# A change to a kernel

A Trainium2 kernel in Tile. Each change is traced through the code before it is run; then its result is given, and at the end why.

## The inputs

The reference program's inputs, by name, type and shape:

~~~text
L0_attn_a_x: float32 [8, 1024, 256]
L0_attn_a_delta_W: float32 [256, 256]
L0_attn_a_delta_b: float32 [256]
L0_attn_a_B_W: float32 [16, 256]
L0_attn_a_B_b: float32 [16]
L0_attn_a_C_W: float32 [16, 256]
L0_attn_a_C_b: float32 [16]
L0_attn_a_A_log: float32 [256, 16]
L0_attn_a_dt_bias: float32 [256]
L0_attn_a_tau: float32 [16]
L0_attn_a_Wi_W: float32 [16, 256]
L0_attn_a_Wi_b: float32 [16]
L0_attn_a_Wr_W: float32 [16, 16]
L0_attn_a_sel_W: float32 [256, 16]
L0_attn_a_sel_b: float32 [256]
L0_attn_a_h0: float32 [1, 16]
L0_attn_b_Wq: float32 [256, 256]
L0_attn_b_Wk: float32 [256, 256]
L0_attn_b_Wv: float32 [256, 256]
L0_attn_b_Wf: float32 [16, 256]
L0_attn_b_Wg1: float32 [16, 256]
L0_attn_b_Wg2: float32 [256, 16]
L0_attn_b_ln_w: float32 [256]
L0_attn_b_Wo: float32 [256, 256]
L0_ffn_Wr: float32 [256, 8]
L0_ffn_W1: float32 [8, 256, 1024]
L0_ffn_W2: float32 [8, 1024, 256]
~~~

## The kernel

This version passes the check below. Parts that the changes do not touch are left out, as marked.

~~~python
from contextlib import ExitStack
from itertools import chain
import concourse.bass as bass
import concourse.tile as tile
from concourse import mybir
from concourse.masks import make_identity
from concourse._compat import with_exitstack
F32 = mybir.dt.float32
F32R = mybir.dt.float32r
BF16 = mybir.dt.bfloat16
I32 = mybir.dt.int32
AF = mybir.ActivationFunctionType
ALU = mybir.AluOpType
AX = mybir.AxisListType
PSUM = bass.MemoryType.PSUM
DRAM = bass.MemoryType.DRAM
IOA = bass.IndirectOffsetOnAxis
P = 128
D = 256
L = 1024
NJ = L // P
NS = 16
# ... lines 23 to 25 left out
C_M, C_R, C_P, C_ID = 256, 257, 258, 259
EPS = 1e-5
BIG = 16384.0
def drain(gen):
    for _ in gen:
        pass
class Builder:
    def __init__(self, ctx, tc, aps, out):
        self.ctx, self.tc, self.nc = ctx, tc, tc.nc
        self.a = aps
        self.out = out
        self.x = aps["x"]
        self.NB = self.x.shape[0]
# ... lines 39 to 49 stand in the diff
        self.ident = T("ident", [P, P])
        make_identity(nc, self.ident)
        self.mhalf = T("mhalf", [P, NJ])
        nc.vector.memset(self.mhalf, -0.5)
        self.ones = T("ones", [P, P])
        nc.vector.memset(self.ones, 1.0)
        self.onesb = T("onesb", [P, P], BF16)
        nc.vector.memset(self.onesb, 1.0)
        self.trib = T("trib", [P, P], BF16)
        nc.vector.memset(self.trib, 1.0)
        nc.gpsimd.affine_select(
            self.trib, self.trib, pattern=[[1, P]], compare_op=ALU.is_ge,
            fill=0.0, base=0, channel_multiplier=-1,
# ... lines 63 to 67 left out
        nc.vector.tensor_scalar(self.tokbig, self.tokbig, BIG, None, ALU.add)
# ... lines 69 to 84 left out
        for i in range(2):
            self.disp.append(dr.tile([NE * self.CAP, RW], F32, name=f"disp{i}", tag=f"disp{i}"))
        self.x2 = dr.tile([self.NTOK, D], F32, name="x2", tag="x2")
        self.xres = dr.tile([self.NTOK, D], F32, name="xres", tag="xres")
        self.cdram = dr.tile([NB, NS, L], F32, name="cdram", tag="cdram")
# ... lines 90 to 101 left out
    def scatter(self, dst, nrows, idx, src, group):
        nc, tc = self.nc, self.tc
        s = nc.gpsimd.indirect_dma_start(
            dst, IOA(idx, 0), src, None, bounds_check=nrows - 1, oob_is_err=False
        )
        tc.declare_no_dep(s.ins, group=group, reason="each scatter writes rows of its own")
        tc.add_to_no_dep_group(group, s.ins)
    def ln_stats(self, pool, x3, tag, n=NJ):
        nc = self.nc
        st = pool.tile([P, n, 6], F32, name=f"st_{tag}", tag=f"st_{tag}")
        mv = pool.tile([P, n, 2], F32, name=f"mv_{tag}", tag=f"mv_{tag}")
        rs = pool.tile([P, n], F32, name=f"rs_{tag}", tag=f"rs_{tag}")
        nb = pool.tile([P, n], F32, name=f"nb_{tag}", tag=f"nb_{tag}")
        for j in range(n):
            nc.vector.bn_stats(st[:, j, :], x3[:, j, 0:D])
            if j % 4 == 3:
                yield
        for j in range(n):
            nc.vector.bn_aggr(mv[:, j, :], st[:, j, :])
        nc.vector.tensor_scalar(rs, mv[:, :, 1], EPS, None, ALU.add)
        nc.vector.tensor_scalar(nb, mv[:, :, 0], -1.0, None, ALU.mult)
        nc.gpsimd.tensor_tensor(rs, rs, self.mhalf[:, 0:n], ALU.pow)
        nc.gpsimd.tensor_tensor(nb, nb, rs, ALU.mult)
        yield
        return nb, rs
    def ssm_pools(self):
        tc = self.tc
        s = self.ssm_ctx = ExitStack()
        self.ssm_c = s.enter_context(tc.tile_pool(name="ssm_c", bufs=1))
        self.p1 = s.enter_context(tc.tile_pool(name="ssm_1", bufs=1))
        self.p2 = s.enter_context(tc.tile_pool(name="ssm_2", bufs=2))
        self.p3 = s.enter_context(tc.tile_pool(name="ssm_3", bufs=3))
        self.psu = s.enter_context(tc.tile_pool(name="ps_u", bufs=3, space=PSUM))
        self.psy = s.enter_context(tc.tile_pool(name="ps_y", bufs=1, space=PSUM))
        self.psm = s.enter_context(tc.tile_pool(name="ps_m", bufs=1, space=PSUM))
    def ssm_setup(self):
        nc, a = self.nc, self.a
# ... lines 139 to 163 stand in the diff
        self.mask = T("mask", [P, 2, NS])
        self.invA = T("invA", [P, 2, NS])
        nc.scalar.activation(amag, al, AF.Exp)
        nc.vector.tensor_scalar(self.negA, amag, -1.0, None, ALU.mult)
        nc.vector.tensor_scalar(self.mask, amag, 1e-6, None, ALU.is_lt)
        nc.vector.tensor_scalar(amag, amag, 1e-6, None, ALU.max)
        nc.vector.reciprocal(amag, amag)
        nc.vector.scalar_tensor_tensor(self.invA, self.mask, 1.0, amag, ALU.subtract, ALU.mult)
        self.dbias = T("dbias", [P, 2])
        nc.vector.tensor_tensor(self.dbias, db, dtb, ALU.add)
        self.diag = T("diag", [P, 2 * NS, P])
        mcnt = T("mcnt", [P, 1])
        nc.vector.tensor_reduce(mcnt, self.mask, AX.XY, ALU.add)
        mp = self.psm.tile([P, 512], F32, name="mp", tag="m")
        nc.tensor.matmul(mp[0:1, 0:1], mcnt, self.ones[:, 0:1], start=True, stop=True)
        self.mflag = T("mflag", [1, 1], I32)
        nc.vector.tensor_copy(self.mflag, mp[0:1, 0:1])
        rp = self.psm.tile([P, 512], F32, name="rp", tag="m")
        nc.tensor.matmul(rp[:NS, 0:1], wrT, self.h0, start=True, stop=True)
        self.cellb = T("cellb", [NS, 1])
        nc.vector.tensor_tensor(self.cellb, rp[:NS, 0:1], wib, ALU.add)
        nc.vector.tensor_scalar(self.cellb, self.cellb, 2.0, None, ALU.mult)
        self.rtau = T("rtau", [NS, 1])
        nc.vector.tensor_scalar(self.rtau, tau, 0.1, 10.0, ALU.max, ALU.min)
        nc.vector.reciprocal(self.rtau, self.rtau)
        nc.vector.tensor_scalar(self.rtau, self.rtau, 0.1, None, ALU.mult)
    def set_diag(self, col):
        for i in range(2 * NS):
# ... lines 192 to 229 stand in the diff
        cp = psm.tile([P, 512], F32, name=f"cp{b}", tag="m")
        for k in range(2):
            nc.tensor.matmul(cp[:NS, 0:1], self.wiT[:, k, :], gc[:, k : k + 1], start=(k == 0), stop=(k == 1))
        nh = p2.tile([NS, 1], F32, name=f"nh{b}", tag="nh")
        nc.scalar.activation(nh, cp[:NS, 0:1], AF.Exp, bias=self.cellb, scale=2.0)
        nc.vector.tensor_scalar(nh, nh, 1.0, None, ALU.add)
        nc.vector.reciprocal(nh, nh)
        nc.vector.tensor_scalar(nh, nh, -2.0, 1.0, ALU.mult, ALU.add)
        nc.vector.tensor_tensor(nh, nh, self.h0, ALU.subtract)
        nc.vector.scalar_tensor_tensor(nh, nh, self.rtau, self.h0, ALU.mult, ALU.add)
        yield
        sp = psm.tile([P, 512], F32, name=f"sp{b}", tag="m")
        for k in range(2):
            nc.tensor.matmul(sp[:, k : k + 1], self.selT[:, k * P : (k + 1) * P], nh, start=True, stop=True)
        sel = p2.tile([P, 2], F32, name=f"sel{b}", tag="sel")
        nc.vector.tensor_tensor(sel, sp[:, 0:2], self.selb, ALU.add)
        nc.scalar.activation(sel, sel, AF.Exp, scale=-1.0)
        nc.vector.tensor_scalar(sel, sel, 1.0, None, ALU.add)
        nc.vector.reciprocal(sel, sel)
        S["sel"] = sel
        yield
        dw = p1.tile([P, 2, D], F32, name=f"dw{b}", tag="dw")
        bc = p1.tile([P, 2, 2 * NS], F32, name=f"bc{b}", tag="bc")
# ... lines 253 to 288 stand in the diff
                        start=(k == 0), stop=(k == 1),
# ... lines 290 to 299 stand in the diff
            nc.gpsimd.tensor_tensor(dl[:, e, :], dl[:, e, :], l1[:, e, :], ALU.add)
            nc.scalar.activation(l1[:, e, :], w[:, e, :], AF.Identity, bias=1.0)
            yield
# ... lines 303 to 312 stand in the diff
            for g in list(bg):
                if next(g, self) is self:
                    bg.remove(g)
        def ld_c(b, n):
            cbcs[b, n] = p3.tile([P, L], F32, name=f"cbc{b}_{n}", tag="cbc", bufs=4)
            nc.sync.dma_start(cbcs[b, n], self.cdram[b, n].partition_broadcast(P))
        def mk_u(b, n, js):
            S = SS[b]
            if (b, n) not in uts:
                uts[b, n] = p2.tile([P, NJ, D], F32, name=f"ut{b}_{n}", tag="ut")
            for j in js:
                nc.scalar.activation(
                    uts[b, n][:, j, :], S["xn"][:, j, :], AF.Copy, scale=S["bt"][:, j, n : n + 1]
                )
        def mk_a(b, n, dh):
            av = avs[b, n, dh] = p3.tile([P, L], F32, name=f"a{b}_{n}_{dh}", tag="av", bufs=4)
            nc.scalar.activation(av, SS[b]["dl"][:, dh, :], AF.Exp, scale=self.negA[:, dh, n : n + 1])
        def mk_t(b, n, dh, hf):
            u = us[b, n, dh, hf] = self.psu.tile([P, 512], F32, name=f"u{b}_{n}_{dh}_{hf}", tag="u")
            for q in range(4):
                nc.tensor.transpose(
                    u[:, q * P : (q + 1) * P], uts[b, n][:, hf * 4 + q, dh * P : (dh + 1) * P], self.ident
                )
        def mk_y(b, n, dh, hf):
            if (b, dh) not in ys:
                ys[b, dh] = self.psy.tile([P, L], F32, name=f"y{b}_{dh}", tag=f"y{dh}")
            c0 = hf * 512
            nc.tensor.matmul(
                ys[b, dh][:, c0 : c0 + 512], self.diag[:, dh * NS + n, :], hvs[b, n, dh][:, c0 : c0 + 512],
                start=(n == 0), stop=(n == NS - 1),
            )
            if hf == 1:
                del hvs[b, n, dh]
                if n == NS - 1:
                    S = SS[b]
                    if dh == 0:
                        S["yT"] = p1.tile([P, 2, L], F32, name=f"yT{b}", tag="w")
                    nc.scalar.activation(
                        S["yT"][:, dh, :], ys.pop((b, dh)), AF.Copy, scale=S["sel"][:, dh : dh + 1]
                    )
                    if dh == 1:
                        bg.append(finish(b, SS.pop(b)))
        def scan_half(b, n, dh, hf):
            av, hv, u = avs[b, n, dh], hvs[b, n, dh], us.pop((b, n, dh, hf))
            c0 = hf * 512
            if masked:
                nc.vector.tensor_tensor(u, SS[b]["dl"][:, dh, c0 : c0 + 512], u, ALU.mult)
            else:
                nc.vector.scalar_tensor_tensor(u, av[:, c0 : c0 + 512], -1.0, u, ALU.add, ALU.mult)
            nc.vector.tensor_tensor_scan(
# ... lines 363 to 371 stand in the diff
        mk_t(*units[0], 1)
        LAG = 4
        NU = len(units)
        for i in range(NU + LAG):
            if i < NU:
                b, n, dh = units[i]
                if n == 0 and dh == 0:
# ... lines 379 to 385 stand in the diff
                    ld_c(b + 1, 1)
                if i + 2 - dh < NU:
                    nx = units[i + 2 - dh]
                    mk_u(nx[0], nx[1], range(4 * dh, 4 * dh + 4))
                if i + 2 < NU:
                    mk_a(*units[i + 2])
            for hf in range(2):
                if i + 1 < NU:
                    mk_t(*units[i + 1], hf)
                if i >= LAG:
                    mk_y(*units[i - LAG], hf)
            if i < NU:
                hvs[b, n, dh] = p3.tile([P, L], F32, name=f"h{b}_{n}_{dh}", tag="hv", bufs=7)
                for hf in range(2):
                    scan_half(b, n, dh, hf)
                nc.gpsimd.tensor_tensor(hvs[b, n, dh], hvs[b, n, dh], cbcs[b, n], ALU.mult)
                avs.pop((b, n, dh))
# ... lines 403 to 405 left out
    def ssm_out(self, b, S, masked, then):
        nc = self.nc
        yT = S["yT"]
        rows = self.p2.tile([P, NJ, RW], F32, name=f"rows{b}", tag="rows")
        xres = self.xres[b * L : (b + 1) * L, :].rearrange("(j p) d -> p j d", p=P)
        nc.sync.dma_start(rows[:, :, 0:D], (self.x[b] if masked else self.xres[b * L : (b + 1) * L, :]).rearrange("(j p) d -> p j d", p=P))
        for q in range(4):
            tp = self.psm.tile([P, 512], F32, name=f"yt{b}_{q}", tag="m")
            for i in range(2):
                for dh in range(2):
                    j = 2 * q + i
                    nc.tensor.transpose(
                        tp[:, i * D + dh * P : i * D + (dh + 1) * P], yT[:, dh, j * P : (j + 1) * P], self.ident
                    )
            nc.vector.tensor_tensor(
                rows[:, 2 * q : 2 * q + 2, 0:D], tp.rearrange("p (i d) -> p i d", d=D),
                rows[:, 2 * q : 2 * q + 2, 0:D], ALU.add,
            )
            yield
        if masked:
            nc.sync.dma_start(xres, rows[:, :, 0:D])
        elif self.stop == "x1":
            nc.sync.dma_start(self.out[b * L : (b + 1) * L, :].rearrange("(j p) d -> p j d", p=P), rows[:, :, 0:D])
        if not masked:
            yield from self.router(b, rows, 0, self.x2, self.p2, self.psm, "m")
    def router(self, b, rows, i, dst, pool, psm, tag):
        nc = self.nc
        NT = NJ
        disp, base = self.disp[i], self.bases[i]
        nb, rs = yield from self.ln_stats(pool, rows, "r")
        eng = nc.vector if b == self.NB - 1 else nc.gpsimd
        lgs = pool.tile([P, NT, NE], F32, name=f"lgs{i}_{b}", tag="r_lgs")
        for qt in range(4):
            j0 = 2 * qt
            t = pool.tile([P, 2, D], F32, name=f"t{i}_{b}_{qt}", tag="rt", bufs=1)
            for q in range(2):
                j = j0 + q
                eng.tensor_scalar(
                    t[:, q, :], rows[:, j, 0:D], rs[:, j : j + 1], nb[:, j : j + 1], ALU.mult, ALU.add
                )
            yield
            tT = pool.tile([P, 2, 256], F32, name=f"tT{i}_{b}_{qt}", tag="rt2", bufs=1)
            tp = psm.tile([P, 512], F32, name=f"rtp{i}_{b}_{qt}", tag=tag)
            for k in range(2):
                for q in range(2):
                    nc.tensor.transpose(
                        tp[:, k * 256 + q * P : k * 256 + (q + 1) * P], t[:, q, k * P : (k + 1) * P], self.ident
                    )
            nc.scalar.copy(tT.rearrange("p k t -> p (k t)"), tp)
            eng.tensor_tensor(t, t, rows[:, j0 : j0 + 2, 0:D], ALU.add)
            nc.sync.dma_start(
                dst[b * L + j0 * P : b * L + (j0 + 2) * P, :].rearrange("(j p) d -> p j d", p=P), t
            )
            yield
            lg = psm.tile([P, 512], F32, name=f"lg{i}_{b}_{qt}", tag=tag)
# ... lines 461 to 466 left out
            nc.vector.tensor_copy(
                lgs[:, j0 : j0 + 2, :].rearrange("p j e -> p (j e)"), lg[:, 0 : 2 * NE]
            )
            yield
        def S(name, shape, dt=F32):
            return pool.tile(shape, dt, name=f"{name}{i}_{b}", tag=f"r_{name}")
        def bc(ap):
# ... lines 474 to 479 left out
        nc.vector.tensor_tensor(ex, lgs, bc(mx), ALU.subtract)
# ... lines 481 to 483 left out
        nc.vector.tensor_reduce(se, ex, AX.X, ALU.add)
# ... lines 485 to 487 left out
        nc.vector.tensor_tensor(sc, sc, bj(self.rank), ALU.mult)
        nc.vector.tensor_reduce(mx, sc, AX.X, ALU.max)
        oh = S("oh", [P, NT, NE])
        nc.vector.tensor_tensor(oh, sc, bc(mx), ALU.is_equal)
# ... lines 492 to 495 left out
        for j in range(NT):
            nc.vector.tensor_tensor(ohc[:, j + 1, :], ohc[:, j, :], ohb[:, j, :], ALU.add)
        yield
        pp = psm.tile([P, 512], F32, name=f"pp{i}_{b}", tag=tag)
# ... lines 500 to 504 left out
        nc.vector.tensor_tensor(pos, pp[:, 0:W].rearrange("p (j e) -> p j e", e=NE), bj(base), ALU.add)
        nc.vector.tensor_tensor(base, base, pp[:, W : W + NE], ALU.add)
        kp = S("kp", [P, NT, NE])
        nc.vector.tensor_tensor(kp, pos, bj(self.elim), ALU.is_lt)
        nc.vector.tensor_tensor(kp, kp, oh, ALU.mult)
        nc.vector.tensor_tensor(pos, pos, oh, ALU.mult)
        kept = S("kept", [P, NT])
        flat = S("flat", [P, NT])
        nc.vector.tensor_reduce(kept, kp, AX.X, ALU.add)
        nc.vector.tensor_reduce(flat, pos, AX.X, ALU.add)
        tb = self.tokbig[:, b * NT : (b + 1) * NT]
        nc.vector.tensor_tensor(flat, flat, tb, ALU.subtract)
        nc.vector.tensor_tensor(flat, flat, kept, ALU.mult)
        nc.vector.tensor_tensor(flat, flat, tb, ALU.add)
        ix = S("ix", [P, NT], I32)
        nc.vector.tensor_copy(ix, flat)
        nc.vector.tensor_copy(rows[:, :, C_M], nb)
        nc.vector.tensor_copy(rows[:, :, C_R], rs)
        nc.vector.tensor_copy(rows[:, :, C_ID].bitcast(I32), self.tok[:, b * NT : (b + 1) * NT])
        yield
        for j in range(NT):
            self.scatter(disp[:, :], NE * self.CAP, ix[:, j : j + 1], rows[:, j, :], f"disp{i}")
            if j % 2:
# ... lines 528 to 556 stand in the diff
        s = self.gla_ctx = ExitStack()
        cp = s.enter_context(tc.tile_pool(name="gla_c", bufs=1))
        self.g1 = s.enter_context(tc.tile_pool(name="gla_1", bufs=1))
        self.g2 = s.enter_context(tc.tile_pool(name="gla_2", bufs=2))
        self.pa = s.enter_context(tc.tile_pool(name="ps_a", bufs=2, space=PSUM))
        self.pc = s.enter_context(tc.tile_pool(name="ps_c", bufs=1, space=PSUM))
        def T(name, shape, dt=F32):
            return cp.tile(shape, dt, name=name, tag=name)
        def split(name, src, shape):
            hi, lo = T(name + "h", shape, F32R), T(name + "l", shape, F32R)
            nc.scalar.copy(hi, src)
            nc.vector.tensor_tensor(lo, src, hi.bitcast(F32), ALU.subtract)
            return hi, lo
        scr = self.g2.tile([P, NJ, RW], F32, name="scr", tag="gx", bufs=2).rearrange("p j c -> p (j c)")
# ... lines 571 to 575 left out
        raw = self.g2.tile([P, NJ, RW], F32, name="wqkvr", tag="gx", bufs=2)
# ... lines 577 to 596 left out
        nc.vector.tensor_scalar(raw, raw, 0.5, None, ALU.mult)
# ... lines 598 to 623 left out
        nc.vector.tensor_tensor(
            self.wg2[32:48, :], wg2r[32:48, :], wg2h[32:48, :].bitcast(F32), ALU.subtract
# ... lines 626 to 635 left out
        for i in range(2):
            nc.vector.tensor_reduce(self.par[:, i : i + 1], bd[:, i::2, 0], AX.X, ALU.add)
# ... lines 638 to 673 left out
        self.fdram = self.dr.tile([self.NB, 2, 64 * 3 * P], BF16, name="fdram", tag="fdram")
        self.adram = self.dr.tile([self.NB, 2, 64 * 3 * P], BF16, name="adram", tag="adram")
# ... lines 676 to 679 left out
        for k in range(2):
            nc.vector.tensor_scalar(wor[:, k, :], wor[:, k, :], lw[:, k : k + 1], None, ALU.mult)
# ... lines 682 to 687 left out
        nc.vector.tensor_tensor(
            self.wo, wor, cm[:, 0:D].unsqueeze(1).to_broadcast([P, 2, D]), ALU.subtract
# ... lines 690 to 700 left out
    def gla_load(self, b, S):
        xt = S["xt"] = self.g2.tile([P, NJ, RW], F32, name=f"gx{b}", tag="gx", bufs=2)
        self.nc.sync.dma_start(
            xt[:, :, 0:D], self.x2[b * L : (b + 1) * L, :].rearrange("(j p) d -> p j d", p=P)
        )
    def gla_pre(self, b, hf):
        t = self.gts[b, hf] = self.g1.tile([P, 4, D], F32, name=f"gt{b}_{hf}", tag="gt")
        r0 = b * L + hf * 512
        self.nc.sync.dma_start(t, self.x2[r0 : r0 + 512, :].rearrange("(j p) d -> p j d", p=P))
    def gla_prep(self, b, hf, S):
# ... lines 711 to 714 left out
        nb, rs = yield from self.ln_stats(g1, t, "g", 4)
        for q in range(4):
            nc.gpsimd.tensor_scalar(
                t[:, q, :], t[:, q, :], rs[:, q : q + 1], nb[:, q : q + 1], ALU.mult, ALU.add
# ... lines 719 to 721 left out
        for _ in range(self.lagp):
# ... lines 723 to 726 left out
        for k in range(2):
            tp = pa.tile([P, 512], F32, name=f"gtp{b}_{k}_{hf}", tag="a")
            for q in range(4):
                nc.tensor.transpose(tp[:, q * P : (q + 1) * P], t[:, q, k * P : (k + 1) * P], self.ident)
            nc.scalar.copy(th[:, k, :], tp)
            nc.vector.tensor_tensor(tl[:, k, :], tp, th[:, k, :].bitcast(F32), ALU.subtract)
            yield
        if (b, hf) != (self.NB - 1, 1):
# ... lines 735 to 746 left out
        nc.vector.tensor_tensor(g1T[64:80, :], fp[64:80, :], gh[64:80, :].bitcast(F32), ALU.subtract)
        yield
        yield
        zp = pa.tile([P, 512], F32, name=f"gz{b}_{hf}", tag="a")
        for q in range(4):
            nc.tensor.transpose(
                zp[:, q * 16 : (q + 1) * 16], fT[96:112, q * P : (q + 1) * P], self.ident[96:112, 96:112]
# ... lines 754 to 756 left out
        nc.vector.tensor_scalar(f, zp[:, 0:64], 0.0, None, ALU.min)
        nc.scalar.activation(w, zp[:, 0:64], AF.Abs)
        nc.scalar.activation(w, w, AF.Exp, scale=-1.0)
        H["f"], H["w"] = f, w
        yield
    def gla_cum(self, b, hf, H):
# ... lines 763 to 765 left out
        l1 = g1.tile([P, 64], F32, name=f"fl{b}_{hf}", tag="fl")
        nc.scalar.activation(l1, w, AF.Ln, bias=1.0)
        nc.vector.tensor_tensor(f, f, l1, ALU.subtract)
        nc.vector.tensor_scalar(l1, w, 1.0, -1.0, ALU.add, ALU.add)
        nc.vector.tensor_tensor(w, w, l1, ALU.subtract)
        nc.vector.tensor_tensor(f, f, w, ALU.subtract)
# ... lines 772 to 776 left out
    def silu(self, z, parts):
# ... lines 778 to 780 left out
        for out, r, cols in parts:
            nc.vector.scalar_tensor_tensor(out, th[r, cols], 1.0, z[r, cols], ALU.add, ALU.mult)
    def gla_proj(self, b, hf, S):
# ... lines 784 to 831 left out
        for pr in range(2):
            tp = pa.tile([P, 512], F32, name=f"kTp{b}_{hf}_{pr}", tag="a")
# ... lines 834 to 901 left out
    def phase_gla(self):
# ... lines 903 to 906 left out
        NB = self.NB
        SS = {0: {}}
        drain(self.gla_prep(0, 0, SS[0]))
        next(setup)
        self.gla_st(0, SS[0])
        drain(self.gla_proj(0, 0, SS[0]))
        units = [(b, hf, i) for b in range(NB) for hf in range(2) for i in range(8)]
        NU = len(units)
        Ws, Ps, sbs, kvs, ovs, its, ogs, prs = {}, {}, {}, {}, {}, {}, {}, {}
# ... lines 916 to 964 left out
            pt = Ps[n] = g2.tile([P, 512], F32, name=f"P{n}", tag="P")
# ... lines 966 to 975 left out
        def mk_sb(n):
            st = SS[units[n][0]]["st"]
            sb = sbs[n] = g2.tile([P, 2, P], F32, name=f"sb{n}", tag="sb", bufs=3)
            nc.vector.tensor_tensor(
                sb, st, self.bdmask.rearrange("p h v -> p (h v)").unsqueeze(1).to_broadcast([P, 2, P]), ALU.mult
            )
        def upd(n):
            b, hf, i = units[n]
            S = SS[b]
            st = S["st"]
            for blk in range(2):
                nc.vector.scalar_tensor_tensor(
                    st[:, blk], st[:, blk], S[hf]["dec"][:, blk, i : i + 1], kvs[n // 2][:, blk, i % 2, :],
                    ALU.mult, ALU.add,
# ... lines 990 to 992 left out
        def mk_i(n):
            b, hf, i = units[n]
# ... lines 995 to 998 left out
            for blk in range(2):
                nc.tensor.matmul(
                    its[n // 2][:, blk, c, :], sb[:, blk], SS[b][hf]["qt"][:, blk, i * 64 : (i + 1) * 64],
                    start=True, stop=True,
                )
        def mk_o(n):
            b, hf, i = units[n]
            H, q, c = SS[b][hf], i // 2, i % 2
# ... lines 1007 to 1019 left out
            it = g2.tile([P, 2, 2, 64], F32, name=f"is{n}", tag="is", bufs=1)
# ... lines 1021 to 1025 left out
            nc.vector.tensor_tensor(o, o, it, ALU.add)
            og = ogs[n // 2] = g2.tile([P, 2, P], F32, name=f"og{n}", tag="og", bufs=4)
            nc.vector.scalar_tensor_tensor(
                og, H["gate"][:, :, q * P : (q + 1) * P], 1.0, o.rearrange("p k c t -> p k (c t)"), ALU.add, ALU.mult
            )
        def mk_st(m):
# ... lines 1032 to 1037 left out
            st6, mv, rs = prs[m // 2]
            og = ogs[m]
            tp = pa.tile([P, 512], F32, name=f"otp{m}", tag="a")
            for k in range(2):
                nc.tensor.transpose(tp[:, k * P : (k + 1) * P], og[:, k, :], self.ident)
            nc.vector.bn_stats(st6[:, m % 2, :], tp[:, 0:D])
            if m % 2:
                for q in range(2):
                    nc.vector.bn_aggr(mv[:, q, :], st6[:, q, :])
                nc.vector.tensor_scalar(rs, mv[:, :, 1], 4.0 * EPS, None, ALU.add)
                nc.gpsimd.tensor_tensor(rs, rs, self.mhalf[:, 0:2], ALU.pow)
        def mk_w(m):
            b, j = m // NJ, m % NJ
            rs = prs[m // 2][2]
# ... lines 1052 to 1055 left out
            xt = SS[b]["xt"]
            nc.vector.scalar_tensor_tensor(
                xt[:, j, 0:D], yp[:, 0:D], rs[:, m % 2 : m % 2 + 1], xt[:, j, 0:D], ALU.mult, ALU.add
            )
            if j == NJ - 1:
                if self.stop == "x3":
                    nc.sync.dma_start(
                        self.out[b * L : (b + 1) * L, :].rearrange("(j p) d -> p j d", p=P), xt[:, :, 0:D]
                    )
                todo.append((b, xt))
        def chain_b(b):
            yield from self.gla_prep(b, 1, SS[b])
            yield from self.gla_proj(b, 1, SS[b])
            if b + 1 < NB:
                SS[b + 1] = {}
                yield from self.gla_prep(b + 1, 0, SS[b + 1])
                self.gla_st(b + 1, SS[b + 1])
                while cur[0] < 16 * b + 8:
                    yield
                yield from self.gla_proj(b + 1, 0, SS[b + 1])
        next(setup)
        self.gla_load(0, SS[0])
# ... lines 1078 to 1085 left out
        for n in range(NU + 4):
            if n < NU:
                b, hf, i = units[n]
                cur[0] = n
                if hf == 0 and i == 0:
                    if b:
                        self.gla_load(b, SS[b])
# ... lines 1093 to 1121 left out
        if self.stop != "x3":
            drain(self.router(b, xt, 1, self.out, self.g1, pa, "a"))
# ... lines 1124 to 1129 left out
    def phase_moe(self, i, dst):
        nc, tc, a = self.nc, self.tc, self.a
        with ExitStack() as s:
            wp = s.enter_context(tc.tile_pool(name=f"moe_w{i}", bufs=2))
            p2 = s.enter_context(tc.tile_pool(name=f"moe_2{i}", bufs=2))
            pst = s.enter_context(tc.tile_pool(name=f"moe_pt{i}", bufs=2, space=PSUM))
            ps1 = s.enter_context(tc.tile_pool(name=f"moe_p1{i}", bufs=3, space=PSUM))
            ps2 = s.enter_context(tc.tile_pool(name=f"moe_p2{i}", bufs=3, space=PSUM))
# ... lines 1138 to 1144 left out
            def weights(e):
                W = {}
                for nm, src, shp in (
                    ("w1", a["W1"][e].rearrange("(k p) f -> p k f", p=P), [P, 2, DFF]),
                    ("w2", a["W2"][e].rearrange("(c p) d -> p c d", p=P), [P, 8, D]),
                ):
                    raw = wp.tile(shp, F32, name=f"{nm}raw{i}_{e}", tag=f"{nm}raw")
                    nc.sync.dma_start(raw, src)
# ... lines 1153 to 1155 left out
                    nc.gpsimd.tensor_tensor(lo, raw, hi.bitcast(F32), ALU.subtract)
                    W[nm] = (hi, lo)
                return W
            def slots(e, g0, ng):
                r0 = e * self.CAP + g0 * P
                rows = p2.tile([P, 4, RW], F32, name=f"sl{i}_{e}_{g0}", tag="sl", bufs=3)
# ... lines 1162 to 1164 left out
                t = p2.tile([P, 4, D], F32, name=f"st{i}_{e}_{g0}", tag="st")
                for q in range(ng):
                    nc.gpsimd.tensor_scalar(
                        t[:, q, :], rows[:, q, 0:D], rows[:, q, C_R : C_R + 1], rows[:, q, C_M : C_M + 1],
                        ALU.mult, ALU.add,
                    )
                N = ng * P
                xh = p2.tile([P, 2, 512], F32R, name=f"xh{i}_{e}_{g0}", tag="xh")
                xl = p2.tile([P, 2, 512], F32R, name=f"xl{i}_{e}_{g0}", tag="xl")
                for k in range(2):
                    tp = pst.tile([P, 512], F32, name=f"mt{i}_{e}_{g0}_{k}", tag="mt")
                    for q in range(ng):
                        nc.tensor.transpose(tp[:, q * P : (q + 1) * P], t[:, q, k * P : (k + 1) * P], self.ident)
                    nc.scalar.copy(xh[:, k, 0:N], tp[:, 0:N])
                    nc.vector.tensor_tensor(xl[:, k, 0:N], tp[:, 0:N], xh[:, k, 0:N].bitcast(F32), ALU.subtract)
                return rows, xh, xl
            def up(e, g0, ng, W, X):
                N = ng * P
                rows, xh, xl = X
                hh = p2.tile([P, 8, 512], F32R, name=f"hh{i}_{e}_{g0}", tag="hh")
                hl = p2.tile([P, 8, 512], F32R, name=f"hl{i}_{e}_{g0}", tag="hl")
                wh, wl = W["w1"]
                for f in range(8):
# ... lines 1188 to 1196 left out
                    nc.scalar.activation(hh[:, f, 0:N], pt[:, 0:N], AF.Relu)
                    nc.vector.scalar_tensor_tensor(
                        hl[:, f, 0:N], pt[:, 0:N], 0.0, hh[:, f, 0:N].bitcast(F32), ALU.max, ALU.subtract
                    )
                return hh, hl
            def down(e, g0, ng, W, X, H):
# ... lines 1203 to 1205 left out
                res = p2.tile([P, 4, D], F32, name=f"res{i}_{e}_{g0}", tag="res")
                for q in range(ng):
# ... lines 1208 to 1215 left out
                    nc.vector.scalar_tensor_tensor(
                        res[:, q, :], pt, rows[:, q, C_P : C_P + 1], rows[:, q, 0:D], ALU.mult, ALU.add
                    )
                    self.scatter(
                        dst, self.NTOK, rows[:, q, C_ID : C_ID + 1].bitcast(I32), res[:, q, :], f"comb{i}"
                    )
            work = [(e, g0, ng) for e in range(NE) for g0, ng in groups]
            W = {0: weights(0)}
            X = slots(*work[0])
            for n, (e, g0, ng) in enumerate(work):
                H = up(e, g0, ng, W[e], X)
                if g0 == 0 and e + 1 < NE:
                    W[e + 1] = weights(e + 1)
                Xn = slots(*work[n + 1]) if n + 1 < len(work) else None
                down(e, g0, ng, W[e], X, H)
                X = Xn
@with_exitstack
# ... lines 1233 to 1239 stand in the diff
    if stop == "x2":
        K.phase_moe(0, K.x2[:, :])
        tc.nc.sync.dma_start(out, K.x2[:, :])
        return
    K.phase_moe(0, K.x2[:, :])
    K.phase_gla()
    if stop == "x3":
        return
    K.phase_moe(1, out)
def layout(inputs):
    import numpy as np
    def A(n):
        return np.asarray(inputs[n])
    r = {
        "x": A("L0_attn_a_x"),
        "A_log": A("L0_attn_a_A_log"),
        "WiT": A("L0_attn_a_Wi_W").T,
        "selT": A("L0_attn_a_sel_W").T,
        "dWT": A("L0_attn_a_delta_W").T,
        "BCWT": np.concatenate([A("L0_attn_a_B_W").T, A("L0_attn_a_C_W").T], axis=1),
        "WrecT": A("L0_attn_a_Wr_W").T,
        "sel_b": A("L0_attn_a_sel_b"),
        "delta_b": A("L0_attn_a_delta_b"),
        "dt_bias": A("L0_attn_a_dt_bias"),
        "B_b": A("L0_attn_a_B_b"),
        "C_b": A("L0_attn_a_C_b"),
        "Wi_b": A("L0_attn_a_Wi_b"),
        "tau": A("L0_attn_a_tau"),
        "h0": A("L0_attn_a_h0"),
# ... lines 1269 to 1279 left out
def kernel(**inputs):
    import numpy as np
    import concourse.bacc as bacc
    from concourse.bass_utils import run_bass_kernel_spmd
    arrays = {f"in_{k}": v for k, v in layout(inputs).items()}
    nc = bacc.Bacc("TRN2", target_bir_lowering=False, num_devices=1)
    aps = {
        k[3:]: nc.dram_tensor(k, v.shape, mybir.dt.from_np(v.dtype), kind="ExternalInput").ap()
        for k, v in arrays.items()
    }
    nb = arrays["in_x"].shape[0]
    out = nc.dram_tensor("out", [nb * L, D], F32, kind="ExternalOutput").ap()
# ... lines 1292 to 1294 left out
    return np.asarray(r.results[0]["out"]).reshape(nb, L, D)
~~~

## The check

Each version is built for the chip and then run in the instruction-level simulator with its race detector on. The run must end, and the outputs must be finite and agree with the reference within bounds. A version can fail by a data race, a semaphore race, a deadlock, NaN or inf, wrong values, a read of memory that it has not written, or a refusal by the build. The simulator fills memory that was never written with NaN and refuses most reads of bytes that still belong to an earlier tile. Tile gives a tile its slot at its first write; tiles of one tag take their slots in the order in which the code first writes them, while other ready work may be reordered; a deadlock over slots is found when the kernel is built.

## Change 1, to the kernel above

~~~diff
--- before.py
+++ after.py
@@ -39,11 +39,13 @@
         self.NTOK = self.NB * L
         self.CAP = int(1.25 * self.NTOK / NE)
         assert self.CAP % P == 0
+    def pools(self):
+        tc, ctx = self.tc, self.ctx
+        self.c = ctx.enter_context(tc.tile_pool(name="const", bufs=1))
+        self.dr = ctx.enter_context(tc.tile_pool(name="dram", bufs=1, space=DRAM))
     def setup(self):
-        nc, tc, ctx, a = self.nc, self.tc, self.ctx, self.a
-        NB = self.NB
-        c = self.c = ctx.enter_context(tc.tile_pool(name="const", bufs=1))
-        dr = self.dr = ctx.enter_context(tc.tile_pool(name="dram", bufs=1, space=DRAM))
+        nc, a = self.nc, self.a
+        NB, c, dr = self.NB, self.c, self.dr
         def T(name, shape, dt=F32):
             return c.tile(shape, dt, name=name, tag=name)
         self.T = T
@@ -139,25 +141,25 @@
         cp = self.ssm_c
         def T(name, shape, dt=F32):
             return cp.tile(shape, dt, name=name, tag=name)
-        def load(name, ap, shape):
+        def load(name, ap, shape, eng=nc.sync):
             t = T(name, shape)
-            nc.sync.dma_start(t, ap)
+            eng.dma_start(t, ap)
             return t
-        al = load("al", a["A_log"].rearrange("(k p) n -> p k n", p=P), [P, 2, NS])
+        al = load("al", a["A_log"].rearrange("(k p) n -> p k n", p=P), [P, 2, NS], nc.scalar)
+        wrT = load("wrT", a["WrecT"], [NS, NS], nc.scalar)
+        self.h0 = load("h0", a["h0"].rearrange("o n -> n o"), [NS, 1], nc.scalar)
+        wib = load("wib", a["Wi_b"].rearrange("(n o) -> n o", o=1), [NS, 1])
+        tau = load("tau", a["tau"].rearrange("(n o) -> n o", o=1), [NS, 1])
         self.wiT = load("wiT", a["WiT"].rearrange("(k p) n -> p k n", p=P), [P, 2, NS])
-        self.selT = load("selT", a["selT"], [NS, D])
+        self.selT = load("selT", a["selT"], [NS, D], nc.scalar)
+        selb = load("selb", a["sel_b"].rearrange("(k p) -> p k", p=P), [P, 2], nc.scalar)
         self.dwT = load("dwT", a["dWT"].rearrange("(k p) e -> p k e", p=P), [P, 2, D])
-        self.bcT = load("bcT", a["BCWT"].rearrange("(k p) n -> p k n", p=P), [P, 2, 2 * NS])
-        wrT = load("wrT", a["WrecT"], [NS, NS])
-        selb = load("selb", a["sel_b"].rearrange("(k p) -> p k", p=P), [P, 2])
         db = load("db", a["delta_b"].rearrange("(k p) -> p k", p=P), [P, 2])
         dtb = load("dtb", a["dt_bias"].rearrange("(k p) -> p k", p=P), [P, 2])
+        self.bcT = load("bcT", a["BCWT"].rearrange("(k p) n -> p k n", p=P), [P, 2, 2 * NS], nc.scalar)
         self.bcb = T("bcb", [2 * NS, 1])
-        nc.sync.dma_start(self.bcb[0:NS, :], a["B_b"].rearrange("(n o) -> n o", o=1))
-        nc.sync.dma_start(self.bcb[NS : 2 * NS, :], a["C_b"].rearrange("(n o) -> n o", o=1))
-        wib = load("wib", a["Wi_b"].rearrange("(n o) -> n o", o=1), [NS, 1])
-        tau = load("tau", a["tau"].rearrange("(n o) -> n o", o=1), [NS, 1])
-        self.h0 = load("h0", a["h0"].rearrange("o n -> n o"), [NS, 1])
+        nc.scalar.dma_start(self.bcb[0:NS, :], a["B_b"].rearrange("(n o) -> n o", o=1))
+        nc.scalar.dma_start(self.bcb[NS : 2 * NS, :], a["C_b"].rearrange("(n o) -> n o", o=1))
         self.selb = selb
         amag = T("amag", [P, 2, NS])
         self.negA = T("negA", [P, 2, NS])
@@ -192,38 +194,42 @@
             self.nc.vector.tensor_scalar(
                 self.diag[:, i, :], self.ident, col[:, i // NS, i % NS : i % NS + 1], None, ALU.mult
             )
-    def load_x(self, b, S):
+    def load_x(self, b, S, alone=False):
         xn = S["xn"] = self.p2.tile([P, NJ, D], F32, name=f"xn{b}", tag="xn")
         src = self.x[b].rearrange("(j p) d -> p j d", p=P)
         for h in range(2):
-            self.nc.sync.dma_start(xn[:, 4 * h : 4 * h + 4, :], src[:, 4 * h : 4 * h + 4, :])
+            eng = self.nc.scalar if alone and h else self.nc.sync
+            eng.dma_start(xn[:, 4 * h : 4 * h + 4, :], src[:, 4 * h : 4 * h + 4, :])
     def prelude(self, b, S, alone=False):
         nc = self.nc
         p1, p2, psm = self.p1, self.p2, self.psm
         if "xn" not in S:
             self.load_x(b, S)
         xn = S["xn"]
-        nb, rs = yield from self.ln_stats(p2, xn, "a")
-        eng = nc.vector if alone else nc.gpsimd
-        for j in range(NJ):
-            eng.tensor_scalar(
-                xn[:, j, :], xn[:, j, :], rs[:, j : j + 1], nb[:, j : j + 1], ALU.mult, ALU.add
-            )
-            if j % 2:
-                yield
         xnT = p1.tile([P, 2, L], F32, name=f"xnT{b}", tag="xnT")
         ga = p2.tile([P, 2, 2], F32, name=f"ga{b}", tag="ga")
-        for k in range(2):
-            for hf in range(2):
-                tp = psm.tile([P, 512], F32, name=f"tp{b}_{k}_{hf}", tag="m")
-                for q in range(4):
-                    nc.tensor.transpose(
-                        tp[:, q * P : (q + 1) * P], xn[:, hf * 4 + q, k * P : (k + 1) * P], self.ident
+        for j0, nj in ((0, 4), (4, 4)) if alone else ((0, NJ),):
+            nb, rs = yield from self.ln_stats(p2, xn[:, j0 : j0 + nj, :], f"a{j0}" if alone else "a", nj)
+            for j in range(nj):
+                xj, rj, nj_ = xn[:, j0 + j, :], rs[:, j : j + 1], nb[:, j : j + 1]
+                if alone and j == 1:
+                    nc.scalar.activation(xj, xj, AF.Identity, bias=nj_, scale=rj)
+                else:
+                    eng = nc.vector if alone and j != 3 else nc.gpsimd
+                    eng.tensor_scalar(xj, xj, rj, nj_, ALU.mult, ALU.add)
+                if j % 2:
+                    yield
+            for hf in range(j0 // 4, (j0 + nj) // 4):
+                for k in range(2):
+                    tp = psm.tile([P, 512], F32, name=f"tp{b}_{k}_{hf}", tag="m")
+                    for q in range(4):
+                        nc.tensor.transpose(
+                            tp[:, q * P : (q + 1) * P], xn[:, hf * 4 + q, k * P : (k + 1) * P], self.ident
+                        )
+                    nc.scalar.activation(
+                        xnT[:, k, hf * 512 : (hf + 1) * 512], tp, AF.Copy, accum_out=ga[:, k, hf : hf + 1]
                     )
-                nc.scalar.activation(
-                    xnT[:, k, hf * 512 : (hf + 1) * 512], tp, AF.Copy, accum_out=ga[:, k, hf : hf + 1]
-                )
-                yield
+                    yield
         gc = p2.tile([P, 2], F32, name=f"gc{b}", tag="gc")
         nc.vector.tensor_tensor(gc, ga[:, :, 0], ga[:, :, 1], ALU.add)
         nc.vector.tensor_scalar(gc, gc, 1.0 / L, None, ALU.mult)
@@ -253,36 +259,38 @@
         for k in range(2):
             nc.vector.tensor_scalar(dw[:, k, :], self.dwT[:, k, :], sel[:, k : k + 1], None, ALU.mult)
             nc.vector.tensor_scalar(bc[:, k, :], self.bcT[:, k, :], sel[:, k : k + 1], None, ALU.mult)
-        cT = p1.tile([2 * NS, L], F32, name=f"cT{b}", tag="cT")
-        for hf in range(2):
-            cps = psm.tile([P, 512], F32, name=f"cps{b}_{hf}", tag="m")
-            for k in range(2):
-                nc.tensor.matmul(
-                    cps[: 2 * NS, :], bc[:, k, :], xnT[:, k, hf * 512 : (hf + 1) * 512],
-                    start=(k == 0), stop=(k == 1),
-                )
-            nc.scalar.activation(
-                cT[:, hf * 512 : (hf + 1) * 512], cps[: 2 * NS, :], AF.Identity, bias=self.bcb
-            )
-            yield
-        nc.sync.dma_start(self.cdram[b], cT[NS:, :])
-        bp = psm.tile([P, 512], F32, name=f"bp{b}", tag="m")
-        for j in range(NJ):
-            nc.tensor.transpose(
-                bp[:, j * NS : (j + 1) * NS], cT[0:NS, j * P : (j + 1) * P], self.ident[0:NS, 0:NS]
-            )
-        bt = p2.tile([P, NJ, NS], F32, name=f"bt{b}", tag="bt")
-        nc.vector.tensor_copy(bt, bp[:, 0 : NJ * NS].rearrange("p (j n) -> p j n", n=NS))
-        S["bt"] = bt
-        yield
         dl = p2.tile([P, 2, L], F32, name=f"dl{b}", tag="dl")
         S["dl"] = dl
         w = p1.tile([P, 2, L], F32, name=f"w{b}", tag="w")
         l1 = p1.tile([P, 2, L], F32, name=f"l1{b}", tag="l1")
-        for e in range(2):
+        def bc_rows():
+            cT = p1.tile([2 * NS, L], F32, name=f"cT{b}", tag="cT")
+            for hf in range(2):
+                cps = psm.tile([P, 512], F32, name=f"cps{b}_{hf}", tag="m")
+                for k in range(2):
+                    nc.tensor.matmul(
+                        cps[: 2 * NS, :], bc[:, k, :], xnT[:, k, hf * 512 : (hf + 1) * 512],
+                        start=(k == 0), stop=(k == 1),
+                    )
+                nc.scalar.activation(
+                    cT[:, hf * 512 : (hf + 1) * 512], cps[: 2 * NS, :], AF.Identity, bias=self.bcb
+                )
+                yield
+            nc.sync.dma_start(self.cdram[b], cT[NS:, :])
+            bp = psm.tile([P, 512], F32, name=f"bp{b}", tag="m")
+            for j in range(NJ):
+                nc.tensor.transpose(
+                    bp[:, j * NS : (j + 1) * NS], cT[0:NS, j * P : (j + 1) * P], self.ident[0:NS, 0:NS]
+                )
+            bt = p2.tile([P, NJ, NS], F32, name=f"bt{b}", tag="bt")
+            nc.vector.tensor_copy(bt, bp[:, 0 : NJ * NS].rearrange("p (j n) -> p j n", n=NS))
+            S["bt"] = bt
+            yield
+        def z_rows(e):
             db = self.dbias[:, e : e + 1]
             for hf in range(2):
-                zp = psm.tile([P, 512], F32, name=f"zp{b}_{e}_{hf}", tag="m")
+                pool, tag = (self.psu, "u") if alone else (psm, "m")
+                zp = pool.tile([P, 512], F32, name=f"zp{b}_{e}_{hf}", tag=tag)
                 for k in range(2):
                     nc.tensor.matmul(
                         zp, dw[:, k, e * P : (e + 1) * P], xnT[:, k, hf * 512 : (hf + 1) * 512],
@@ -290,10 +298,28 @@
                     )
                 cols = slice(hf * 512, (hf + 1) * 512)
                 nc.scalar.activation(w[:, e, cols], zp, AF.Abs, bias=db)
-                nc.scalar.activation(dl[:, e, cols], zp, AF.Relu, bias=db)
+                if alone:
+                    nc.vector.tensor_scalar(dl[:, e, cols], zp, db, 0.0, ALU.add, ALU.max)
+                else:
+                    nc.scalar.activation(dl[:, e, cols], zp, AF.Relu, bias=db)
                 yield
             nc.scalar.activation(w[:, e, :], w[:, e, :], AF.Exp, scale=-1.0)
             yield
+        if alone:
+            yield from z_rows(0)
+            yield from bc_rows()
+            yield from z_rows(1)
+            for e in range(2):
+                nc.scalar.activation(l1[:, e, :], w[:, e, :], AF.Ln, bias=1.0)
+                c = self.p3.tile([P, L], F32, name=f"c{b}_{e}", tag="hv", bufs=7)
+                nc.vector.tensor_scalar(c, w[:, e, :], 1.0, None, ALU.add)
+                nc.vector.scalar_tensor_tensor(c, c, 1.0, w[:, e, :], ALU.subtract, ALU.subtract)
+                nc.vector.tensor_tensor(dl[:, e, :], dl[:, e, :], l1[:, e, :], ALU.add)
+                nc.vector.tensor_tensor(dl[:, e, :], dl[:, e, :], c, ALU.subtract)
+            return
+        yield from bc_rows()
+        for e in range(2):
+            yield from z_rows(e)
         nc.scalar.activation(l1, w, AF.Ln, bias=1.0)
         yield
         for e in range(2):
@@ -303,10 +329,11 @@
             nc.vector.scalar_tensor_tensor(w[:, e, :], l1[:, e, :], 1.0, w[:, e, :], ALU.subtract, ALU.subtract)
             nc.gpsimd.tensor_tensor(dl[:, e, :], dl[:, e, :], w[:, e, :], ALU.subtract)
             yield
-    def ssm_run(self, masked, spawn, finish, SS):
+    def ssm_run(self, masked, batches, spawn, finish, SS):
         nc = self.nc
         p1, p2, p3 = self.p1, self.p2, self.p3
-        units = [(b, n, dh) for b in range(self.NB) for n in range(NS) for dh in range(2)]
+        units = [(b, n, dh) for b in batches for n in range(NS) for dh in range(2)]
+        b0, b1 = batches[0], batches[-1]
         bg = []
         cbcs, uts, avs, us, hvs, ys = {}, {}, {}, {}, {}, {}
         def tick():
@@ -363,9 +390,9 @@
                 hv[:, c0 : c0 + 512], av[:, c0 : c0 + 512], u,
                 0.0 if hf == 0 else hv[:, 511:512], ALU.mult, ALU.add,
             )
-        ld_c(0, 0)
-        ld_c(0, 1)
-        mk_u(0, 0, range(NJ))
+        ld_c(b0, 0)
+        ld_c(b0, 1)
+        mk_u(b0, 0, range(NJ))
         mk_a(*units[0])
         mk_a(*units[1])
         mk_t(*units[0], 0)
@@ -379,7 +406,7 @@
                     spawn(b, bg, SS)
                 if dh == 0 and n + 2 < NS:
                     ld_c(b, n + 2)
-                if dh == 0 and n == NS - 1 and b + 1 < self.NB:
+                if dh == 0 and n == NS - 1 and b < b1:
                     while bg:
                         tick()
                     ld_c(b + 1, 0)
@@ -528,29 +555,30 @@
                 yield
     def phase_ssm(self):
         nc, tc = self.nc, self.tc
-        self.ssm_pools()
-        self.ssm_setup()
         flag = nc.values_load(self.mflag[0:1, 0:1], min_val=0, max_val=D * NS)
-        def run(masked, SS):
+        def run(masked, batches, SS):
             def spawn(b, bg, SS):
-                if b == 0 and not masked:
+                if masked:
+                    return
+                if b == 0:
                     bg.append(self.init_all())
                 if b + 1 < self.NB:
                     SS[b + 1] = {}
                     bg.append(self.prelude(b + 1, SS[b + 1]))
-            self.ssm_run(masked, spawn, lambda b, S: self.ssm_out(b, S, masked, None), SS)
+            self.ssm_run(masked, batches, spawn, lambda b, S: self.ssm_out(b, S, masked, None), SS)
+        drain(self.prelude(0, self.S0, alone=True))
+        self.set_diag(self.invA)
         with tc.If(flag > 0) as cond:
             self.set_diag(self.mask)
-            SS = {0: {}}
-            drain(self.prelude(0, SS[0]))
-            run(True, SS)
+            for b in range(self.NB):
+                S = {}
+                drain(self.prelude(b, S))
+                run(True, [b], {b: S})
+            self.set_diag(self.invA)
         with cond.Else():
             for b in range(self.NB):
                 nc.scalar.dma_start(self.xres[b * L : (b + 1) * L, :], self.x[b])
-        S0 = {}
-        drain(self.prelude(0, S0, alone=True))
-        self.set_diag(self.invA)
-        run(False, {0: S0})
+        run(False, list(range(self.NB)), {0: self.S0})
         self.ssm_ctx.close()
     def gla_setup(self):
         nc, tc, a = self.nc, self.tc, self.a
@@ -1233,7 +1261,12 @@
 def hybrid_block(ctx, tc, aps, out, stop=None):
     K = Builder(ctx, tc, aps, out)
     K.stop = stop
+    K.pools()
+    K.ssm_pools()
+    K.S0 = {}
+    K.load_x(0, K.S0, alone=True)
     K.setup()
+    K.ssm_setup()
     K.phase_ssm()
     if stop == "x1":
         return
~~~

### Trace

1. The hunks in order.
- H1: pool creation moves to `pools()`; `setup` reads `self.c`, `self.dr`.
- H2: `ssm_setup` loads are reordered, some issued from `nc.scalar`; shapes unchanged.
- H3: `load_x` gains `alone`; `prelude` normalises in two groups of 4 when alone (tags `a0`, `a4`), spread over Vector, Scalar, GpSimd; touches `xn`, `xnT`, `ga`, PSUM tag `m`.
- H4: `bc_rows`, `z_rows` become generators; alone puts `zp` on tag `u`.
- H5: alone uses Vector for the Relu, and a new softplus tail with tile `c` on tag `hv`.
- H6 to H8: `ssm_run` takes `batches`; `b0`, `b1` replace 0 and `NB`.
- H9: prelude 0 and `set_diag(invA)` move in front of `tc.If`; the masked pass runs per batch.
- H10: `pools`, `ssm_pools`, `load_x` precede `setup`, `ssm_setup`.

2. H1, H10: the pool order stays const, dram, ssm pools. `load_x` needs `self.p2` and `self.x`, both set by then. `setup` now allocates const tiles while the ssm pools are open; part of `setup` is left out, so any pool opened there is not visible.

3. H2: plain copies without cast from the Scalar queue. The Trainium skill, page "DMA: Bandwidth & Descriptors", counts DMAs from ACT as hardware-generated like those from SP and allows plain copies there. Each tile is loaded before its first reader; `bcb` gets both halves.

4. H3, alone, first group j0=0, nj=4: `ln_stats` reads `xn[:, 0:4]`, written by the sync DMA. j=0 and 2 go to Vector, j=1 to Scalar, j=3 to GpSimd. Is the Scalar form equal? `activation` gives `rs*x + nb`, and `nb` is already `-mean*rs`; equal. `range(0,1)` gives hf=0, reading j=0..3. Second group: `range(1,2)` gives hf=1, j=4..7. All four `ga[:, k, hf]` and all of `xnT` are written before `gc`. Not alone: `range(0,2)`, same coverage, loops swapped.

5. H4, H5, alone: `zp` takes four tiles on tag `u` (3 slots), each read at once by Abs and the Vector op, so the fourth finds a freed slot. Scalar and Vector both read one `zp` bank; Tile serialises two engines on one bank of a tile. `(zp + db) max 0` equals the Relu with bias; one PSUM tensor input, pointer scalar in SBUF, legal. Tail: `c = w+1`, then `(c-1)-w`, then `dl + l1 - c`. The other path forms `l1 = w+1`, `w = (l1-1)-w`, `dl -= w` after adding the logarithm: the same sum. Both `c` tiles die inside the prelude, freeing `hv`.

6. H6 to H8, unmasked: `b0=0`, `b1=NB-1`, so `b < b1` is `b+1 < NB`. Masked with `[b]`: NU=32; `i+2-dh < NU` stops at unit 30; no `ld_c(b+1, ...)`. Indices stay inside the batch.

7. H9, lifetimes. What of `S0` lives across the `If`? `xn0` (tag `xn`), `dl0` (`dl`), `bt0` (`bt`), `sel0` (`sel`), all in `p2`, `bufs=2`. They are written before the block and read after it by `mk_u`, `mk_a`, `mk_y`. Each tag therefore has one slot left for the branch. The `p1` tiles `xnT`, `dw`, `bc`, `cT`, `w`, `l1` have their last reader inside prelude 0, so their single slots are free at entry. `cdram[0]` is rewritten in the branch with the same batch's values.

8. Does one slot suffice? Branch trip b=0: `S = {}`, so `load_x` writes a new `xn0` into the second slot. Its last reader is `mk_u` at i=29 (unit 30, js 4..7); `dl`'s is `scan_half` at i=31; `sel`'s is the `yT` copy at i=35. Trip b=1 writes `xn1` only after `run(True, [0], ...)` has been traced, so its slot waits on readers that come earlier in the code and need nothing of batch 1. The last trip is the same. The masked `spawn` returns at once, which removes the overlapped prelude that would have needed a third slot. One condition remains: `finish` is appended to `bg` at i=35 and reads `yT` on tag `w` (1 slot), which prelude b+1 writes. Lines 403 to 405, which would drain `bg`, are left out. `ssm_out` masked takes `rows` and `m` only, no held tag. No cycle appears in the printed lines.

9. Names. `xn0`, `dl0`, `tp0_0_0` are created outside, then inside the branch. The passing code creates these names inside, then outside, so repeated names build. New is that both `xn0` tiles, and both `dl0` tiles, are alive together; each pair shares a tag with two slots, and they are separate Python objects. How the builder assigns slots to a branch while a tagged tile outlives it is not printed, and the Trainium skill does not say.

10. `diag` order. Outside: `set_diag(invA)`. Taken branch: `mask`, masked runs, then `invA` again as the branch's last act. Else branch: `invA` stays. Both reach `run(False, ...)` with `invA`. `diag` is allocated in `ssm_setup` and first written before the block, all 32 planes, on both paths.

11. `xres`. Else copies `x[b]` for every b; the taken branch writes it in `ssm_out` per batch. The unmasked `ssm_out` reads it after the block. `mflag` is written in `ssm_setup`, which precedes `values_load`. `init_all` is still spawned only unmasked at b=0.

12. Space. PSUM: `u` 3 banks, `y0` and `y1` 2 each, `m` 1: 8, no new tag. SBUF growth is the `a0`, `a4` statistics: 4×6×4 = 96 B, 32 B, 16 B, 16 B per partition, two slots, two groups, about 640 B before padding. `c` is 4096 B, the `hv` size, with `bufs=7` matching. The total cannot be formed, since `RW` and several tiles are left out.

13. Same-engine neighbours. The Vector tail writes `c` and reads it in the next instruction, then `dl` twice; Tile draws these edges from the tile accesses. The Trainium skill, page "VectorE: DVE Perf Modes", warns of two SBUF inputs starting in different quadrants; `c`, `w`, `dl`, `l1` all start at partition 0. The removed overlapped masked prelude carried no hand-written wait.

14. Weighing. No printed line gives a certain fault. The riskiest new access is the in-branch write of `xn`, `dl`, `bt`, `sel` while the `S0` tiles hold one of two slots; `if masked: return` with `run(True, [b], {b: S})` keeps the branch to one live tile per tag. A slot deadlock at build stays possible through the unseen tail of `ssm_run` or the branch's slot handling, and an SBUF overflow less so. The version is expected to pass.

Verdict before the run: it passes the check (chance of passing: 66 in 100).

### Result

The version deadlocked.

~~~text
DeadlockException: Deadlock detected!
Tile ohc0_2_12606 (needed by I-12607, InstMemset from kernel.py::522) is waiting for a slot of tag 'r_ohc' of pool 'ssm_2' (bufs=2); all of that tag's slots are held by ohc0_0_10286, ohc0_1_11446.
Tile xn0_429 (needed by I-396, BassTileConditionalBlock from kernel.py::571) is waiting for a slot of tag 'xn' of pool 'ssm_2' (bufs=2); only 1 of that tag's slots is held (by xn0_81), but this control-flow block can't start until as many are free as its body uses.
If the tiles on a line above must be live at the same time, raise bufs= for their tag or give some of them another tag.
  line 1325, in kernel: with tile.TileContext(nc) as tc:
~~~

## Trying a fix

The second line of the message names the blocker. `xn0_81`, loaded into S0 before `tc.If`, is read after the block by the unmasked `mk_u`, so it holds one of the two `xn` slots. The conditional block I-396 starts only when as many `xn` slots are free as its body uses. Per batch the body calls `prelude(b, S)` with a new `S = {}`, so each batch makes another `xn` tile and the body rotates through two slots. Its `xn0_429` never fits. The `r_ohc` wait is likely downstream: `ohc0_2_12606` is a later router's tile. Moving prelude 0 before the block set this off. `dl`, `bt` and `sel` have the same overlap. The body must use one slot of each; sharing tiles between masked batches does that without the space that a larger `bufs` costs.

~~~diff
--- before.py
+++ after.py
@@ -196,5 +196,7 @@
             )
     def load_x(self, b, S, alone=False):
-        xn = S["xn"] = self.p2.tile([P, NJ, D], F32, name=f"xn{b}", tag="xn")
+        if "xn" not in S:
+            S["xn"] = self.p2.tile([P, NJ, D], F32, name=f"xn{b}", tag="xn")
+        xn = S["xn"]
         src = self.x[b].rearrange("(j p) d -> p j d", p=P)
         for h in range(2):
@@ -248,5 +250,7 @@
         for k in range(2):
             nc.tensor.matmul(sp[:, k : k + 1], self.selT[:, k * P : (k + 1) * P], nh, start=True, stop=True)
-        sel = p2.tile([P, 2], F32, name=f"sel{b}", tag="sel")
+        if "sel" not in S:
+            S["sel"] = p2.tile([P, 2], F32, name=f"sel{b}", tag="sel")
+        sel = S["sel"]
         nc.vector.tensor_tensor(sel, sp[:, 0:2], self.selb, ALU.add)
         nc.scalar.activation(sel, sel, AF.Exp, scale=-1.0)
@@ -260,6 +264,7 @@
             nc.vector.tensor_scalar(dw[:, k, :], self.dwT[:, k, :], sel[:, k : k + 1], None, ALU.mult)
             nc.vector.tensor_scalar(bc[:, k, :], self.bcT[:, k, :], sel[:, k : k + 1], None, ALU.mult)
-        dl = p2.tile([P, 2, L], F32, name=f"dl{b}", tag="dl")
-        S["dl"] = dl
+        if "dl" not in S:
+            S["dl"] = p2.tile([P, 2, L], F32, name=f"dl{b}", tag="dl")
+        dl = S["dl"]
         w = p1.tile([P, 2, L], F32, name=f"w{b}", tag="w")
         l1 = p1.tile([P, 2, L], F32, name=f"l1{b}", tag="l1")
@@ -283,5 +288,7 @@
                     bp[:, j * NS : (j + 1) * NS], cT[0:NS, j * P : (j + 1) * P], self.ident[0:NS, 0:NS]
                 )
-            bt = p2.tile([P, NJ, NS], F32, name=f"bt{b}", tag="bt")
+            if "bt" not in S:
+                S["bt"] = p2.tile([P, NJ, NS], F32, name=f"bt{b}", tag="bt")
+            bt = S["bt"]
             nc.vector.tensor_copy(bt, bp[:, 0 : NJ * NS].rearrange("p (j n) -> p j n", n=NS))
             S["bt"] = bt
@@ -571,6 +578,7 @@
         with tc.If(flag > 0) as cond:
             self.set_diag(self.mask)
+            S = {}
             for b in range(self.NB):
-                S = {}
+                self.load_x(b, S)
                 drain(self.prelude(b, S))
                 run(True, [b], {b: S})
~~~

The branch now makes one tile each of `xn`, `dl`, `bt` and `sel`, so it needs one slot beside the one S0 holds. Each masked batch overwrites them after the previous batch's readers, which Tile orders; no buffer is added. Unmasked batches still get fresh dictionaries. The shared dictionary also carries `yT`, which is safe if the left-out tail of `ssm_run` drains `bg`, as is likely. Other tags or an SBUF total could still show a hidden fault, but passing is more likely. Chance of passing: 79 in 100.

The patched version passed the check.

The pass confirms that the slot deadlock is gone; the patched version was not run on a chip. The patch cures the fault for the check. It gives up double buffering of these four tiles between masked batches, while prelude 0 stays in front of the `If`. No run tested the `sel`, `dl` and `bt` hunks alone. That the unseen tail of `ssm_run` drains `bg` was a guess at left-out lines.

## Why change 1 failed

The deciding rule comes from the message: a control-flow block starts only once as many slots of a tag are free as the tiles first written in its body use. The block waits for a slot whose release waits for readers behind the block. In the original kernel `prelude(0, S0, alone=True)` followed the block, so no `xn` tile lived across it. No output shows whether the check took the branch.

On a chip. The build stops while the instructions are being ordered, so no program exists and nothing reaches a chip.

The trace in hindsight. Step 7 found the place: four `S0` tiles held across the `If`, "one slot left for the branch". Step 8 asked "Does one slot suffice?" and closed with "No cycle appears in the printed lines". It assumed that slots inside a branch are granted tile by tile as earlier readers finish. Its indices (29, 31, 35) are right, but they do not settle a block that needs its slots free before it starts.

Step 9 noted that the branch's slot handling was not printed. Step 14 still relied on `if masked: return` and the one-batch run, and ranked the deadlock as only possible.

The printed code showed the risk: `S = {}` inside `for b in range(self.NB)` allocates several tiles of a `bufs=2` tag while one slot is freed only after the block. The counts in steps 5 and 12 hold. The SBUF overflow of step 14 did not occur: the patched version passed with tags `a0` and `a4` in place.

To carry over. When a tile is first written in front of a control-flow block and still read behind it, check whether the body also allocates tiles of its tag. Compare the slots the body uses with those free at entry, not with the number of tiles live at one moment inside it.
